# Five-layer graph neural network over 3,125 nodes and 50,000 edges

A Trainium2 kernel in raw Bass, and a series of changes to it. Each change is traced through the code, then its result is given.

For each of 200 pairs, DVE, Pool and ACT build one-hot edge sets in a ring (`next_set`, `rest_set`, `q_first`, `q_next`, `q_rest`), and PE multiplies them into count and weight tiles in PSUM banks 0 to 3. ACT copies each tile into `stage_c` and `stage_w`, and SP stores the finished blocks to DRAM and loads the count blocks back, transposed, into `BLK16`. The layers then run on PE: `aggregate` sums 25 blocks per node tile into `agg`, followed by transposes and weight products, while ACT and DVE write the rows of the next layer. Double buffers are chosen by parity, and counting semaphores such as `s_used`, `s_taken`, `s_blk`, `s_z0` and `s_zD`, some with a starting credit, order the engines.

## The inputs

The reference program's inputs, by name, type and shape:

~~~text
x: float32 [3125, 256]
src: int32 [50000]
dst: int32 [50000]
edge_attr_64: float32 [50000, 64]
edge_weight: float32 [50000]
L0_gnn_W_l1: float32 [256, 256]
L0_gnn_b1: float32 [256]
L0_gnn_W_r1: float32 [256, 256]
L0_gnn_W_l2: float32 [256, 256]
L0_gnn_b2: float32 [256]
L0_gnn_W_r2: float32 [256, 256]
L1_gnn_W: float32 [256, 256]
L1_gnn_b: float32 [256]
L2_gnn_W_message: float32 [320, 256]
L2_gnn_mlp_W0: float32 [256, 256]
L2_gnn_mlp_b0: float32 [256]
L2_gnn_mlp_W1: float32 [256, 256]
L2_gnn_mlp_b1: float32 [256]
L2_gnn_mlp_W2: float32 [256, 256]
L2_gnn_mlp_b2: float32 [256]
L2_gnn_ln_aggr_scale: float32 [256]
L2_gnn_ln_aggr_bias: float32 [256]
L2_gnn_ln_out_scale: float32 [256]
L2_gnn_ln_out_bias: float32 [256]
L3_gnn_W_self: float32 [256, 256]
L3_gnn_W_neigh: float32 [256, 256]
~~~

## The kernel

This version passes the check below. Parts that the changes do not touch are left out, as marked.

~~~python
from contextlib import ExitStack
import numpy as np
import concourse.bass as bass
from concourse import mybir
from concourse.alu_op_type import AluOpType as ALU
F32, F16, BF16, I32 = mybir.dt.float32, mybir.dt.float16, mybir.dt.bfloat16, mybir.dt.int32
ACT = mybir.ActivationFunctionType
AX = mybir.AxisListType
P = 128
N, D, E, DE = 3125, 256, 50000, 64
NT = -(-N // P)
NR = N - (NT - 1) * P
ET = -(-E // P)
ER = E - (ET - 1) * P
EB = -(-ET // P)
G = 16
PER = P // G
NG = NT * PER
GW = NT * G
H = G // 2
HW = GW // 2
SG = P // H
TOPK = 32
PAD_DST = 4095
ZW = 2 * D + 2
SETS = 4 * P
SLOTS = 4
REST_AT = 2 * SETS
Q_AT = REST_AT + SLOTS * SETS
RINGW = (Q_AT + 2 * HW + 4 * GW + 1) // 2
NPAIR = NT // 2
EC = 18
EPAD = ET - 1 + EC
EPIECE = (ET - 1) // (NT - 1)
CR = 2
PH_START, PH_SAGE1, PH_SAGE2, PH_GCN, PH_INTER, PH_MAXK = range(6)
LN_EPS, LN_EPS_INTER = 1e-5, 1e-6
SCALE_CONV = 8 + 1 + 5 + 5
SCALES = SCALE_CONV + 2 * 4 + 1 + 2 * 5
H_SCALE = 2048.0
SB = 5
LOWEST = -3.4e38
PREP_ROWS = 6 + 2 + 5 + 2
PREP_SCAN = PREP_ROWS + 4 + 8 + 4
PREP_STEPS = PREP_SCAN + 8 * 1 + 17 + 3
ROUND = 1.5 * 2.0 ** 23
PE_TABLES = 4 * EB + 2
def build(nc, x, src, dst, edge_attr, edge_weight, w, out):
    ctx = ExitStack()
    with ctx:
        def sb(name, shape, dt):
            return ctx.enter_context(nc.sbuf_tensor(name, shape, dt))
        def sem(name):
            return ctx.enter_context(nc.semaphore(name))
        cnt_dram = nc.dram_tensor("cnt_blocks", (NT * P, NT * P), F16, kind="Internal").ap()
        turned_dram = nc.dram_tensor("turned_blocks", (NT, P, NT * P), F16, kind="Internal").ap()
        wgt_dram = nc.dram_tensor("wgt_blocks", (NT * P, NT * P), F32, kind="Internal").ap()
        ea_dram = nc.dram_tensor("edge_sums", (NT * P, DE), F32, kind="Internal").ap()
        eap_dram = nc.dram_tensor("edge_features_padded", (P, EPAD, DE), F32, kind="Internal").ap()
        XW, ZF = NT * D, -(-NT * ZW // 16) * 8
        BLKF = NT * P
        PREP = 3 * EB * P
        arena = sb("arena", [P, 2 * XW + 2 * ZF + 2 * BLKF], F32)
        def region(at, words):
            return arena[:, at:at + words]
        o_r, o_z0, o_z1, o_blk = XW, 2 * XW, 2 * XW + ZF, 2 * XW + 2 * ZF
        X = region(0, XW).rearrange("p (n d) -> p n d", d=D)
        R_ = region(o_r, XW).rearrange("p (n d) -> p n d", d=D)
        ZH = [region(o, NT * ZW // 2).bitcast(F16) for o in (o_z0, o_z1)]
        ZFULL = [region(o, XW) for o in (o_z0, o_z1)]
# ... lines 71 to 82 left out
        NCOL = EB * P
# ... lines 84 to 98 left out
        def wk(ap, n):
            return ap.rearrange("p (k n) -> p k n", n=n)
# ... lines 101 to 106 left out
        off_n = sb("off_n", [P, NT], F32)
        w_col = sb("w_col", [P, 2, 3], F32)
        e_raw = sb("e_raw", [P, EC, DE], F32)
        e_key = sb("e_key", [P, EC], F32)
        e_sum = sb("e_sum", [P, DE], F32)
        nidx = sb("nidx", [P, 4], F32)
        zeros = sb("zeros", [P, P], BF16)
        ones_row = sb("ones_row", [1, P], F32)
        work = sb("work", [P, 13, D], F32)
        stage_c = [work[:, :, :].rearrange("p a d -> p (a d)")[
            :, b * BLKF // 2:(b + 1) * BLKF // 2].bitcast(F16).rearrange("p (t s) -> p t s", s=GW) for b in range(2)]
        hrow = [work[:, b, :] for b in range(2)]
        hT = [work[:, 2 + b, :] for b in range(2)]
        urow = work[:, 9, :]
        YT, keep1, orow = (work[:, k, :] for k in (1, 3, 4))
        GT = [work[:, 5 + k, :] for k in range(4)]
        irow, inner_row, keep0, cand = (work[:, k, :] for k in (9, 10, 11, 12))
        keep = [keep0, keep1]
        count_scratch = work[:, 8:10, :].rearrange("p a d -> p (a d)")[:, 0:ET]
        mean_row, mean_T = work[:, 7, :], work[:, 10, :]
        small = sb("small", [P, 32], F32)
        bn, mv, sd, rs, eps_outer, eps_inner, mx8 = (small[:, 0:6], small[:, 6:8], small[:, 9:10], small[:, 10:11],
                                                     small[:, 11:12], small[:, 12:13], small[:, 16:24])
        bn_o, mv_o, sd_o, rs_o = small[:, 24:30], small[:, 30:32], small[:, 13:14], small[:, 14:15]
        scale_f = sb("scale", [P, 3, 14], F32)
        scale_i = scale_f[:, :, :].bitcast(I32)
        (conv_scale, conv_back), (top_scale, top_back), (msg_scale, msg_back) = (
            (scale_f[:, k, 8:9], scale_f[:, k, 9:10]) for k in range(3))
        rdeg_conv = sb("rdeg_conv", [P, NT], F32)
        rdeg = sb("rdeg", [P, NT], F32)
        stat = sb("stat", [P, 2, EB], F32)
        scan = work[0:1, 4:8, :].rearrange("o (a b) d -> o a (b d)", a=2)
        tab_f = sb("tab_f", [P, 20, 2], F32)
        tab = sb("tab", [1, 6 * P], I32)
        ea_now = sb("ea_now", [P, P], F32)
        eaT = sb("eaT", [P, P], F32)
        ps = ctx.enter_context(nc.psum_tensor("ps", [P, 8, 512], F32))
        agg = [ps[:, b, :] for b in range(2)]
        tp = [ps[:, 2 + b, 0:D] for b in range(2)]
        mmo = [ps[:, 4 + b, :] for b in range(2)]
        back_ps, tv, mlp_ps, edge_t = ps[:, 3, 0:D], ps[:, 5, 0:D], ps[:, 6, 0:D], ps[:, 7, 0:P]
        conv_t, conv_ps = ps[:, 6, 0:D], ps[:, 7, 0:D]
        own_t, own_ps = ps[:, 4, 0:D], ps[:, 5, 0:D]
        e_ps = ps[:, 6, 0:3 * DE]
        cnt_ps = [ps[:, b, :] for b in range(2)]
        wgt_ps = [ps[:, 2 + b, :] for b in range(2)]
# ... lines 153 to 158 left out
        s_hotS = sem("s_ready")
        s_hotQ = sem("q_ready")
        s_hotP = sem("weighted_s_of_pool_ready")
        s_restS = sem("rest_s_ready")
# ... lines 163 to 212 left out
        s_q = sem("mlp_layer_multiplied")
        s_y = sem("mlp_layer_activated")
        s_g = sem("mlp_layer_added")
        s_tb = sem("mlp_rows_back")
        s_tbfree = sem("mlp_rows_read")
        s_varI = sem("inner_variance_ready")
        s_stdI = sem("inner_deviation_ready")
        s_varO = sem("outer_variance_ready")
        s_stdO = sem("outer_deviation_ready")
        s_wpad = sem("edge_weight_padding_set")
        s_ean = sem("edge_sums_at_hand")
        s_eat = sem("edge_sums_transposed")
        s_eac = sem("edge_transpose_copied")
        s_done = sem("rows_final")
        s_out = sem("output_stored")
        block = ctx.enter_context(nc.Block())
        def wait(e, s, v):
            if not isinstance(v, int):
                e.wait_ge(s, e.snap(v))
            elif v > 0:
                e.wait_ge(s, v)
        def long_loop(e, count):
            return nc.Fori(0, count, engines=[e.engine], hint_back_edge=True)
        def staggered(e, phase, body):
            g0 = NT * phase
            for n in range(2):
                body(n, g0 + n, (g0 + n) % 2, n // 2, True, n > 0, False)
            with e.Fori(0, (NT - 3) // 2) as j:
                for c in range(2):
# ... lines 242 to 254 left out
        def within(n, back):
            return not isinstance(n, int) or 0 <= n - back < NT
        class Chain:
            def __init__(self, e, s):
                self.e, self.s, self.v = e, s, 0
            def __call__(self, ins):
                ins.then_inc(self.s, 1)
                self.v += 1
                self.e.wait_ge(self.s, self.v)
        def drained(e):
            def step(ins):
                e.drain()
            return step
# ... lines 268 to 276 left out
        def one(ap, n):
            return ap[:, n:n + 1] if isinstance(n, int) else ap[:, bass.ds(n, 1)]
        def span(ap, start, width):
            return ap[:, start:start + width] if isinstance(start, int) else ap[:, bass.ds(start, width)]
        def node(ap, n):
            return ap[:, n, :] if isinstance(n, int) else ap[:, bass.ds(n, 1), :].rearrange("p a d -> p (a d)")
        def bounded(v, low, high):
            return nc.s_assert_within(v, low, high, skip_runtime_bounds_check_because="the table is clamped to it")
        def zin(i):
            return i % 2
        def edge_chunks(e, kind, c, chunk):
# ... lines 288 to 294 left out
            with e.Fori(lo, hi, EC) as t:
                k = e.snap(step_of[kind], min_val=0, max_val=1 << 20)
                chunk(k, t)
                e.reg_add(step_of[kind], step_of[kind], 1)
        def next_set(par, part):
            at = par * SETS + part * P
            return ring[:, at:at + P]
        def rest_set(i, part):
            at = REST_AT + i % SLOTS * SETS + part * P
            return ring[:, at:at + P]
        def q_first(par):
            return ring[:, Q_AT + par * HW:Q_AT + (par + 1) * HW]
        def q_next(par):
            at = Q_AT + 2 * HW + par * GW
            return ring[:, at:at + GW]
        def q_rest(par):
            at = Q_AT + 2 * HW + (2 + par) * GW
            return ring[:, at:at + GW]
        step_of = {}
        def pairs_of(e, kind, c, which):
            lo, many = (0, PER) if which == "rest" else (PER, PER) if which == "fixed" else (0, 2 * PER)
            at = c * (2 * PER) + lo
            _, packed = nc.values_load_multi_w_load_instructions(
                tab[0:1, at:at + many] if isinstance(c, int) else tab[0:1, bass.ds(at, many)],
                engines=[kind], min_val=0, max_val=ET * 512 + ET + 1,
                skip_runtime_bounds_check_because="the table is clamped to it")
            return packed
        def high_of(e, v):
            return bounded(e.snap(v >> 9), 0, ET)
        def low_of(e, v):
            return bounded(e.snap(v & 511), 0, ET)
        def end_of(e, v):
            return bounded(e.snap(v & 511), 1, ET + 1)
        def start_walk(e, kind):
            if kind not in step_of:
                step_of[kind] = e.alloc_register("sets")
            e.reg_mov(step_of[kind], 0)
        @block.sync
        def _(sp):
# ... lines 334 to 374 left out
            def store(c, par):
                pad_edges(c)
                wait(sp, s_taken, c * PER + (PER + CR))
                sp.dma_start(cnt_dram[bass.ds(c * P, P), :].rearrange("(t d) (g s) -> (d g) t s", d=H, g=SG),
                             stage_c[par].rearrange("p t (h s) -> p (t h) s", s=HW)).then_inc(s_store_c[par], 16)
                sp.dma_start(wgt_dram[bass.ds(c * P, P), :].rearrange("(t d) (g s) -> (d g) t s", d=H, g=SG),
                             stage_w[par].rearrange("p t (h s) -> p (t h) s", s=HW)).then_inc(s_store_w[par], 16)
# ... lines 382 to 384 left out
            def load_turned(n, par):
                sp.dma_start_transpose(BLK16[par].rearrange("p (b d) -> p b d", d=P),
                                       cnt_dram[bass.ds(n * P, P), :]).then_inc(s_blk[par], 16)
# ... lines 388 to 394 left out
            for b in range(2):
                sp.wait_ge(s_store_c[b], 16 * NPAIR)
                load_turned(b, b)
            for b in range(2):
                keep(b, 0, b)
            store(NT - 1, 0)
            def load_late_weights(turn):
                sp.wait_ge(s_used, 2 * NG + 4)
                if turn == 1:
                    for h, of in enumerate(("L3_gnn_W_neigh", "L3_gnn_W_self")):
                        sp.dma_start(wk(late["W_maxk"], 2 * D)[:, :, h * D:(h + 1) * D],
                                     w[of].rearrange("(k p) n -> p k n", p=P)).then_inc(s_wlate, 16)
                    sp.dma_start(wk(late["W_msg"], D), w["L2_gnn_W_message"][0:D, :].rearrange("(k p) n -> p k n", p=P)
                                 ).then_inc(s_wlate, 16)
                    sp.wait_ge(s_wpad, 1)
                    sp.dma_start(late["W_edge"][0:DE, :], w["L2_gnn_W_message"][D:D + DE, :]).then_inc(s_wlate, 16)
                    return
                if turn == 2:
                    for name, of in (("b_gcn", "L1_gnn_b"), ("s_out", "L2_gnn_ln_out_scale"), ("b_out", "L2_gnn_ln_out_bias")):
                        sp.dma_start(late[name], w[of].rearrange("(o n) -> o n", o=1).broadcast_to([P, D])
                                     ).then_inc(s_wlate, 16)
                    return
                for name, of in (("W_gcn", "L1_gnn_W"), ("mlp0", "L2_gnn_mlp_W0"), ("mlp1", "L2_gnn_mlp_W1"),
                                 ("mlp2", "L2_gnn_mlp_W2")):
                    sp.dma_start(wk(late[name], D), w[of].rearrange("(k p) n -> p k n", p=P)).then_inc(s_wlate, 16)
            start_walk(sp, mybir.EngineType.SP)
            def store_edges(n):
                wait(sp, s_etaken, n + 1)
                sp.dma_start(ea_dram[bass.ds(n * P, P), :], e_sum[:, :]).then_inc(s_store_e, 16)
            for i in range(5):
                def load(n, q, h, par, i=i):
# ... lines 426 to 429 left out
                        def chunk(k, t):
                            wait(sp, s_esplit, k)
                            sp.sem_inc(s_made, 1)
                            sp.dma_start(e_raw[:, :, :], eap_dram[:, bass.ds(t, EC), :]).then_inc(s_eraw, 16)
# ... lines 434 to 445 left out
                    if i == 3:
                        wait(sp, s_eat, n)
                        sp.dma_start(ea_now[:, 0:DE], ea_dram[bass.ds(n * P, P), :]).then_inc(s_ean, 16)
                if i == 0:
                    load(2, 2, 1, 0)
# ... lines 451 to 462 left out
                    keep(NT - 3, NT // 2 - 1, 0)
                    sp.wait_ge(s_store_c[0], 16 * (NPAIR + 1))
                    load(NT - 1, NT - 1, NT // 2, 0)
                    keep(NT - 2, NT // 2 - 1, 1)
# ... lines 467 to 479 left out
            def store_out(n, g, h, par):
                wait(sp, s_done, n + 1)
                sp.dma_start(out[bass.ds(n * P, P), :], node(X, n)).then_inc(s_out, 16)
# ... lines 483 to 488 left out
        def _(pool):
# ... lines 490 to 496 left out
            pool.affine_select(out=ident[:, :], in_=ident[:, :], compare_op=ALU.not_equal, fill=1.0, base=0,
                               pattern=[[-1, P]], channel_multiplier=1).then_inc(s_const, 1)
            pool.iota(iota1[:, :], pattern=[[1, GW]], base=1, channel_multiplier=0,
                      allow_small_or_imprecise_dtypes=True).then_inc(s_const, 1)
            pool.iota(off_g[:, :], pattern=[[GW, NG]], base=0, channel_multiplier=0,
                      allow_small_or_imprecise_dtypes=True).then_inc(s_const, 1)
            pool.iota(off_n[:, :], pattern=[[P, NT]], base=0, channel_multiplier=0,
                      allow_small_or_imprecise_dtypes=True).then_inc(s_const, 1)
            pool.iota(nidx[:, :].rearrange("p (b k) -> p b k", k=2), pattern=[[2 * P, 2], [1, 2]], base=0,
                      channel_multiplier=2,
                      allow_small_or_imprecise_dtypes=True).then_inc(s_const, 1)
            pool.memset(zeros[:, :], 0.0).then_inc(s_const, 1)
            pool.memset(ea_now[:, :], 0.0)
            pool.memset(eps_outer, LN_EPS).then_inc(s_const, 1)
            pool.memset(eps_inner, LN_EPS_INTER).then_inc(s_const, 1)
            pool.memset(ones_row[:, :], 1.0).then_inc(s_const, 1)
            pool.memset(ring[:, REST_AT + (SLOTS - 1) * SETS:REST_AT + SLOTS * SETS], 0.0)
            pool.memset(col[:, :, 0:1], 0.0).then_inc(s_const, 1)
            pool.memset(late["W_edge"], 0.0).then_inc(s_wpad, 1)
            pool.memset(ZH[0].rearrange("p (n k) -> p n k", k=ZW)[:, :, 2 * D:2 * D + 2], 1.0).then_inc(s_ones, 1)
            pool.wait_ge(s_rs, 1)
            chain(pool.tensor_scalar(h_all, rs_all, H_SCALE, None, ALU.mult))
            pool.tensor_tensor(shift_all, nmean_all, h_all, ALU.mult).then_inc(s_rs, 1)
            pool.wait_ge(s_prep, PREP_STEPS)
            pool.wait_ge(s_prep_pe, PE_TABLES + 2)
            def second(n):
                wait(pool, s_z0, n + 1 + CR)
                pool.sem_inc(s_made, 1)
                pool.tensor_tensor(span(ZH[0], n * ZW + D, D), own_row, span(ZH[0], n * ZW, D), ALU.subtract
                                   ).then_inc(s_z2, 1)
            def weigh_pair(c, i, v):
# ... lines 528 to 533 left out
                for k in range(3):
                    m = pool.tensor_scalar(next_set(par, k + 1), next_set(par, 0), w[:, k:k + 1], 1.0,
                                           ALU.mult, ALU.mult)
                m.then_inc(s_hotP, 1)
            with long_loop(pool, NT) as c:
                packed = pairs_of(pool, mybir.EngineType.Pool, c, "fixed")
# ... lines 540 to 543 left out
            def mlp_sums(n):
                for l in range(3):
                    wait(pool, s_y, n * 3 + (l + 1))
                    pool.tensor_tensor(GT[l + 1], GT[l], YT, ALU.add).then_inc(s_g, 1)
# ... lines 548 to 550 left out
        def _(act):
# ... lines 552 to 555 left out
            def take(c, par, t):
                wait(act, s_used, (c * PER + t) * 2 + 6)
                act.activation(stage_c[par][:, t, :], cnt_ps[t % 2][:, 0:GW], ACT.Copy)
                act.activation(stage_w[par][:, t, :], wgt_ps[t % 2][:, 0:GW], ACT.Copy).then_inc(s_taken, 1)
            def weigh_pair(c, i, v):
                n, par = c * PER + i, i % 2
                k_reg = step_of[mybir.EngineType.Activation]
                with act.Fori(high_of(act, v), end_of(act, v)) as t:
# ... lines 564 to 566 left out
                    act.activation(rest_set(i, 3), rest_set(i, 0), ACT.Copy,
                                   scale=one(col[:, C_W2, :], t)).then_inc(s_restA, 1)
                    act.reg_add(k_reg, k_reg, 1)
            def first_rows(n):
# ... lines 571 to 575 left out
                act.activation(own_row, node(X, n), ACT.Relu, bias=one(shift_all, n),
                               scale=one(h_all, n)).then_inc(s_zD, 1)
            def first_part(n):
                wait(act, s_zD, n + 1 + CR)
                act.activation(span(ZH[0], n * ZW, D), own_row, ACT.Copy).then_inc(s_z0, 1)
            def own_copy(n):
                wait(act, s_ownT, n + 1)
                act.activation(ownT, own_t, ACT.Copy, scale=1.0 / H_SCALE).then_inc(s_ownC, 1)
            def own_take(n):
                wait(act, s_ownM, n + 1)
                act.activation(node(R_, n), own_ps, ACT.Copy).then_inc(s_own, 1)
            def chunk(c, half, par):
                packed = pairs_of(act, mybir.EngineType.Activation, c, "rest")
                for i in range(PER):
                    weigh_pair(c, i, packed[i])
                    if i == 1:
                        wait(act, s_store_c[par], half * 16)
                        wait(act, s_store_w[par], half * 16)
                    if i:
# ... lines 595 to 611 left out
            act.wait_ge(s_mean, 1)
            act.activation(nmean_all, row_sum, ACT.Copy, scale=-1.0 / D).then_inc(s_mean, 1)
            act.wait_ge(s_mean, 2)
            for n in range(NT):
# ... lines 616 to 618 left out
            act.wait_ge(s_var, 1)
            act.activation(sd_all, sq_all, ACT.Sqrt, bias=eps_outer, scale=1.0 / D).then_inc(s_std, 1)
            act.wait_ge(s_prep, PREP_STEPS)
            start_walk(act, mybir.EngineType.Activation)
# ... lines 623 to 628 left out
            def deviation(k, eps=eps_outer):
                wait(act, s_var, k + 1)
                act.activation(sd, mv[:, 1:2], ACT.Sqrt, bias=eps).then_inc(s_std, 1)
            def copy_transpose(g, par):
                wait(act, s_tp, g + 1 + CR)
                wait(act, s_mm, g - 1 + CR)
                act.activation(hT[par], tp[par], ACT.Relu).then_inc(s_hT, 1)
            def first_z(n, g, par, z, scale=1.0):
                wait(act, s_mm, g + 1 + CR)
                act.activation(span(z, n * ZW, D), mmo[par][:, 0:D], ACT.Copy, scale=scale).then_inc(s_z0, 1)
            def row_phase(phase, z, ln, ahead=None):
                g0 = NT * phase
                if ahead:
# ... lines 642 to 653 left out
            def copy_conv(n):
                wait(act, s_moT, n + 1)
                wait(act, s_conv, n)
                act.activation(mean_T, conv_t, ACT.Copy, scale=1.0 / H_SCALE).then_inc(s_moC, 1)
            def sage1(n, g, par, half, at0, at1, at2):
                if at1:
# ... lines 660 to 668 left out
            def whole_z(n, g, par):
                wait(act, s_mm, g + 1 + CR)
                act.activation(span(ZFULL[0], n * D, D), mmo[par][:, 0:D], ACT.Copy).then_inc(s_z0, 1)
            row_phase(PH_SAGE2, whole_z, 1)
            act.wait_ge(s_scale, SCALES)
            start_walk(act, mybir.EngineType.Activation)
            def cast_edges(k, t):
                wait(act, s_eraw, k * 16 + 16)
                wait(act, s_eused, k)
                act.activation(e_part[:, :, 0, :], e_raw[:, :, :], ACT.Copy).then_inc(s_epart, 1)
                wait(act, s_erest, k + 1)
                act.activation(e_part[:, :, 1, :], e_raw[:, :, :], ACT.Copy).then_inc(s_epart, 1)
            row_phase(PH_GCN, lambda n, g, par: first_z(n, g, par, ZH[1], msg_scale), NT + 1,
                      ahead=lambda n: edge_chunks(act, mybir.EngineType.Activation, n, cast_edges))
            g0 = NT * PH_INTER
            def message_rows(n, par):
                wait(act, s_agg, n + (NT * 3 + 1 + CR))
                wait(act, s_inner, n)
                act.activation(irow, agg[par][:, 0:D], ACT.Relu, scale=msg_back).then_inc(s_aggfree, 1)
            def edge_copy(n):
                wait(act, s_eat, n + 1)
                act.activation(eaT[:, :], edge_t, ACT.Copy, scale=msg_scale).then_inc(s_eac, 1)
            def inner_deviation(n):
                wait(act, s_varI, n + 1)
                act.activation(sd, mv[:, 1:2], ACT.Sqrt, bias=eps_inner).then_inc(s_stdI, 1)
            def outer_deviation(n, k):
                wait(act, s_varO, n * 2 + (k + 1))
                act.activation(sd_o, mv_o[:, 1:2], ACT.Sqrt, bias=(eps_inner, eps_outer)[k]).then_inc(s_stdO, 1)
            def inner_rows(n):
                wait(act, s_tv, n + 1)
                for k in range(2):
                    a = act.activation(GT[0][:, k * P:(k + 1) * P], tv[:, k * P:(k + 1) * P], ACT.Identity,
                                       bias=mlp_col[:, 4, k:k + 1], scale=mlp_col[:, 3, k:k + 1])
                a.then_inc(s_g0, 1)
            def mlp(n, l):
# ... lines 704 to 708 left out
            def transpose_out(n):
                wait(act, s_tp, n + (g0 + 1 + CR))
                wait(act, s_mm, n + (g0 + CR))
                act.activation(hT[0], tp[0], ACT.Relu).then_inc(s_hT, 1)
            def take_top(n, par):
# ... lines 714 to 716 left out
                act.activation(keep[par], mmo[0][:, 0:D], ACT.Copy, scale=top_scale)
                act.activation(node(R_, n), mmo[0][:, D:2 * D], ACT.Copy).then_inc(s_z0, 1)
            def inter(n, h, par):
                if within(n, 1):
# ... lines 721 to 743 left out
        def _(dve):
# ... lines 745 to 794 left out
            def tiles_under(into, row, n, op):
                chain(dve.tensor_scalar(count_scratch, ps[:, row, 0:ET], nidx[:, n:n + 1], 0.0, op, ALU.add,
                                        accum_out=into))
# ... lines 798 to 835 left out
            def edge_rows(into, t, s_S):
                return dve.tensor_scalar(into, iota1[:, 0:P], one(col[:, C_S, :], t), None, ALU.is_equal
                                         ).then_inc(s_S, 1)
            def edge_cols(n, into, wide, t, s_Q):
                dve.tensor_scalar(into, iota1[:, 0:wide], one(off_g, n), one(col[:, C_Q, :], t),
                                  ALU.add, ALU.is_equal).then_inc(s_Q, 1)
            def hot_pair(c, i, v, fixed_):
                n, par = c * PER + i, i % 2
                k_reg = step_of[mybir.EngineType.DVE]
                wait(dve, s_used, n * 2 + 1)
                edge_cols(n, q_first(par), HW, high_of(dve, fixed_), s_hotQ)
                u = low_of(dve, fixed_)
                wait(dve, s_used, n * 2 + 2)
                edge_rows(next_set(par, 0), u, s_hotS)
                dve.reg_add(room, k_reg, 1)
                with dve.Fori(high_of(dve, v), end_of(dve, v)) as t:
                    wait(dve, s_restused, dve.snap(room, min_val=1, max_val=1 << 20))
                    edge_rows(rest_set(i, 0), t, s_restS)
                    dve.tensor_scalar(rest_set(i, 1), iota1[:, 0:P], one(col[:, C_S, :], t), one(col[:, C_W0, :], t),
                                      ALU.is_equal, ALU.mult)
                    edge_cols(n, q_rest(par), GW, t, s_restQ)
                    dve.reg_add(k_reg, k_reg, 1)
                    dve.reg_add(room, k_reg, 2)
                edge_cols(n, q_next(par), GW, u, s_hotQ)
            with long_loop(dve, NT) as c:
                packed = pairs_of(dve, mybir.EngineType.DVE, c, "both")
                for i in range(PER):
                    hot_pair(c, i, packed[i], packed[PER + i])
            chain = drained(dve)
            dve.sem_inc(s_aggfree, CR)
            def spread():
                dve.bn_aggr(mv, bn).then_inc(s_var, 1)
            def scaled(rows_, into, k):
                wait(dve, s_std, k + 1)
                chain(dve.reciprocal(rs, sd))
                return dve.tensor_scalar(into, rows_, mv[:, 0:1], rs, ALU.subtract, ALU.mult)
            def norm(rows_, into, k):
                chain(dve.bn_stats(bn, rows_))
                spread()
                dve.drain()
                return scaled(rows_, into, k)
            def hrow_free(g):
                wait(dve, s_tp, g - 1 + CR)
            def second_part(n, g, par, scale):
                wait(dve, s_z0, g + 1 + CR)
                return dve.scalar_tensor_tensor(out=span(ZH[1], n * ZW + D, D), in0=mmo[par][:, 0:D], scalar=scale,
                                                in1=span(ZH[1], n * ZW, D), op0=ALU.mult, op1=ALU.subtract)
            def agg_read(q):
                wait(dve, s_agg, q + 1 + CR)
            def agg_done():
                dve.sem_inc(s_aggfree, 1)
            def sage_post(n, g, par):
                second_part(n, g, par, conv_scale)
                dve.tensor_tensor(node(R_, n), mmo[par][:, D:2 * D], b_early[:, 1, :], ALU.add).then_inc(s_zD, 1)
# ... lines 890 to 915 left out
            def across(k, many, pe_steps):
                dve.wait_ge(s_scale_pe, pe_steps)
                step(dve.tensor_reduce(scale_f[0:1, k, 10:10 + many],
                                       ps[0:1, 7, 0:many * P].rearrange("p (m c) -> p m c", c=P), AX.X, ALU.max))
            def powers(k, t):
                c, i = scale_f[:, k], scale_i[:, k]
                step(dve.tensor_scalar(c[:, 6:7], t, 1e-30, None, ALU.max))
                step(dve.tensor_scalar(i[:, 7:8], i[:, 6:7], 23, None, ALU.arith_shift_right))
                step(dve.tensor_scalar(i[:, 8:9], i[:, 7:8], -1.0, 260.0, ALU.mult, ALU.add))
                step(dve.tensor_scalar(i[:, 9:10], i[:, 7:8], -6.0, None, ALU.add))
                step(dve.tensor_scalar(i[:, 8:10], i[:, 8:10], 23, None, ALU.logical_shift_left))
# ... lines 927 to 934 left out
            def conv_scales():
                across(0, 2, 1)
                dve.wait_ge(s_scale_pe, 2)
                step(dve.scalar_tensor_tensor(out=bias_c[:, 0:1], in0=ps[:, 7, 2 * P:2 * P + 1], scalar=2.0 * D,
                                              in1=bias_c[:, 0:1], op0=ALU.mult, op1=ALU.add))
                step(dve.tensor_tensor(bias_c[:, 0:1], ps[:, 7, 2 * P + 1:2 * P + 2], bias_c[:, 0:1], ALU.mult))
                powers(0, bias_c[:, 0:1])
                assert step.v == SCALE_CONV
            dve.wait_ge(s_own, NT)
            dve.wait_ge(s_store_c[1], 16 * NPAIR)
            dve.sem_inc(s_row, NT)
            def mean(n, g, par):
                agg_read(g - NT)
                a = agg[1 - par]
                chain(dve.tensor_scalar(one(rdeg, n), a[:, D:D + 1], 1.0, None, ALU.max))
                chain(dve.reciprocal(one(rdeg, n), one(rdeg, n)))
                wait(dve, s_moT, n)
                dve.tensor_scalar(mean_row, a[:, 0:D], one(rdeg, n), None, ALU.mult).then_inc(s_mo, 1)
                agg_done()
            def convolved(n, g, par):
                if isinstance(n, int) and n == 0:
                    dve.wait_ge(s_store_c[0], 16 * (NPAIR + 1))
                wait(dve, s_conv, n + 1)
                hrow_free(g)
# ... lines 959 to 978 left out
            def post_sage2(n, g, par):
                wait(dve, s_z0, g + 1 + CR)
                dve.sem_inc(s_zD, 1)
# ... lines 982 to 985 left out
            def late_largest():
                across(1, 2, 3)
# ... lines 988 to 1003 left out
            def post_gcn(n, g, par):
                second_part(n, g, par, msg_scale).then_inc(s_zD, 1)
            start_walk(dve, mybir.EngineType.DVE)
            def split_edges(c):
# ... lines 1008 to 1039 left out
                def pick(from_):
                    if t:
                        dve.max(out=mx8, in_=from_)
                def strike(from_):
                    if t:
                        dve.match_replace(out=cand, in_to_replace=mx8, in_values=from_, imm_value=LOWEST)
# ... lines 1046 to 1123 left out
        def _(pe):
# ... lines 1125 to 1131 left out
            def transpose_rows_of(a, from_):
                for c in range(EB):
                    pe.transpose(ps[:, a % 4, c * P:(c + 1) * P], from_[:, c, :], ident[:, :]).then_inc(s_prep_pe, 1)
# ... lines 1135 to 1151 left out
            start_walk(pe, mybir.EngineType.PE)
            def product(bank, wide, rows_, cols, start=False):
                return pe.matmul(bank[:, 0:wide], rows_, cols, start=start, stop=True, skip_group_check=True)
            def build_pair(c, i, v):
                n, par = c * PER + i, i % 2
                counts, weights = cnt_ps[par], wgt_ps[par]
                k_reg = step_of[mybir.EngineType.PE]
                wait(pe, s_taken, n + 1)
                wait(pe, s_hotQ, n * 2 + 1)
                product(counts, HW, rest_set(i - 1, 0), q_first(par), start=True)
                product(weights, HW, rest_set(i - 1, 1), q_first(par), start=True)
                product(weights, HW, rest_set(i - 1, 2), q_first(par))
                product(weights, HW, rest_set(i - 1, 3), q_first(par)).then_inc(s_used, 1)
                with pe.Fori(high_of(pe, v), end_of(pe, v)):
                    k = pe.snap(k_reg, min_val=0, max_val=1 << 20)
                    wait(pe, s_restQ, k + 1)
                    product(counts, GW, rest_set(i, 0), q_rest(par))
                    product(weights, GW, rest_set(i, 1), q_rest(par))
                    wait(pe, s_restA, k + 1)
                    product(weights, GW, rest_set(i, 2), q_rest(par))
                    product(weights, GW, rest_set(i, 3), q_rest(par)).then_inc(s_restused, 1)
                    pe.reg_add(k_reg, k_reg, 1)
                wait(pe, s_hotQ, n * 2 + 2)
                product(counts, GW, next_set(par, 0), q_next(par))
                wait(pe, s_hotP, n + 1)
                product(weights, GW, next_set(par, 1), q_next(par))
                product(weights, GW, next_set(par, 2), q_next(par))
                product(weights, GW, next_set(par, 3), q_next(par)).then_inc(s_used, 1)
            def own_transpose(n):
                wait(pe, s_zD, n + 1 + CR)
                for k in range(2):
                    m = pe.transpose(own_t[:, k * P:(k + 1) * P], own_row[:, k * P:(k + 1) * P], ident[:, :])
                m.then_inc(s_ownT, 1)
            def own_multiply(n):
                wait(pe, s_ownC, n + 1)
                wait(pe, s_own, n)
                pe.matmul(own_ps, ones_row[0:1, :], b_early[0:1, 0, :], start=True, stop=False)
                for k in range(2):
                    m = pe.matmul(own_ps, ownT[:, k * P:(k + 1) * P], W_early[:, 0, k, D:2 * D], start=False,
                                  stop=(k == 1))
                m.then_inc(s_ownM, 1)
# ... lines 1193 to 1218 left out
            def aggregate(i, n, q, h, par, b0, b1):
                if b0 == 0:
                    wait(pe, s_blk[par], h * 16 + 16)
                    wait(pe, s_aggfree, q - 1 + CR)
                for b in range(b0, b1):
                    if i == 2:
                        m = pe.matmul(agg[par][:, 0:D], BLK32[par][:, b * P:(b + 1) * P],
                                      ZFULL[0][:, b * D:(b + 1) * D], start=(b == 0), stop=(b == NT - 1),
                                      skip_group_check=True)
                        continue
                    for part, wide in ((1, D + (i == 0)), (0, D)):
                        m = pe.matmul(agg[par][:, 0:wide], BLK16[par][:, b * P:(b + 1) * P],
                                      ZH[zin(i)][:, b * ZW + part * D:b * ZW + part * D + wide],
                                      start=(b == 0 and part == 1), stop=(b == NT - 1 and part == 0),
                                      skip_group_check=True)
                if b1 == NT:
                    m.then_inc(s_agg, 1)
            def z_ready(phase):
                for s in (s_z0, s_zD):
                    pe.wait_ge(s, NT * (phase + 1) + CR)
            def begun_early(i, b0, b1, n=0):
                q = NT * i + n
                for s in (s_z0, s_zD):
                    pe.wait_ge(s, NT * i + b1 + CR)
                aggregate(i, n, q, q // 2, q % 2, b0, b1)
# ... lines 1244 to 1256 left out
            def row_layer(i, W, c0, c1, beside=None, early=None, late_step=None):
                phase = i + 1
                q0, g0 = NT * i, NT * phase
                if beside:
                    beside(0)
                z_ready(i)
                aggregate(i, 0, q0, q0 // 2, q0 % 2, NT - 1, NT)
                if early:
                    early()
                def body(n, q, h, par):
                    if late_step and isinstance(n, int) and n == NT - 1:
                        late_step()
                    aggregate(i, n, q, h, par, 0, c0)
                    if beside:
                        beside(n)
                    transpose_rows(q + (NT - 1), par)
                    aggregate(i, n, q, h, par, c0, c1)
                    multiply(q + (NT - 1), par, W)
                    aggregate(i, n, q, h, par, c1, NT)
                tiles(pe, i, body, first=1, peel=1 if late_step else 0)
                g = g0 + NT - 1
                begun_early(phase, 0, 12)
                transpose_rows(g, g % 2)
                begun_early(phase, 12, 18)
                multiply(g, g % 2, W)
                begun_early(phase, 18, NT - 1)
# ... lines 1283 to 1288 left out
            def conv_multiply(n):
                wait(pe, s_moC, n + 1)
                wait(pe, s_row, n + NT)
                for k in range(2):
                    m = pe.matmul(conv_ps, mean_T[:, k * P:(k + 1) * P], W_early[:, 0, k, 0:D], start=(k == 0),
                                  stop=(k == 1))
                m.then_inc(s_conv, 1)
            def sage1(n, g, par, half, at0, at1, at2):
                cuts = [0, 9, 14, 17, 21, NT]
                first = isinstance(n, int)
                steps = [lambda: (spread_row(12, 0) if first and n == 1 else None,
                                  conv_transpose(n - 1) if at1 else None),
                         lambda: (pe.wait_ge(s_scale, 14) if first and n == 1 else None,
                                  conv_multiply(n - 1) if at1 else None),
                         lambda: transpose_rows(g - 2, par) if at2 else None,
                         lambda: multiply(g - 2, par, W_early[:, 1]) if at2 else None,
                         lambda: None]
                ahead = [0, 6, 12, 14, 16, 16] if first and n == NT else [16, 18, 20, 21, 22, NT - 1]
                for k, step in enumerate(steps):
                    if at0:
                        aggregate(0, n, n, half, 1 - par, cuts[k], cuts[k + 1])
                    elif ahead[k] < ahead[k + 1]:
                        begun_early(1, ahead[k], ahead[k + 1])
                    step()
                if first and n == 0:
                    turn_largest(8, ((0, 4), (0, 5)))
            def turn_largest(steps, cols):
                pe.wait_ge(s_scale, steps)
                for j, (k, c) in enumerate(cols):
                    m = pe.matmul(ps[0:1, 7, j * P:(j + 1) * P], scale_f[:, k, c:c + 1], ident[:, :],
                                  start=True, stop=True, skip_group_check=True)
                m.then_inc(s_scale_pe, 1)
            def spread_row(steps, k):
                pe.wait_ge(s_scale, steps)
                pe.matmul(ps[:, 7, 2 * P:2 * P + 2], ones_row[0:1, :], scale_f[0:1, k, 10:12],
                          start=True, stop=True, skip_group_check=True).then_inc(s_scale_pe, 1)
            z_ready(0)
            pe.wait_ge(s_z2, NT)
            pe.wait_ge(s_ones, 1)
            staggered(pe, PH_SAGE1, sage1)
            pe.wait_ge(s_wlate, 16 * 11)
            def late_largest():
                turn_largest(SCALE_CONV + 8, ((1, 4), (2, 4)))
            def late_spread():
                spread_row(SCALE_CONV + 9, 1)
            row_layer(1, wk(late["W_gcn"], D), 19, 23, early=late_largest, late_step=late_spread)
            start_walk(pe, mybir.EngineType.PE)
            row_layer(2, wk(late["W_msg"], D), 12, 18, beside=edge_walk)
            pe.wait_ge(s_wpad, 1)
            i = 3
            q0, g0 = NT * i, NT * PH_INTER
            maxk_w = wk(late["W_maxk"], 2 * D)
            def edges_in(n):
                wait(pe, s_ean, n * 16 + 16)
                wait(pe, s_eac, n)
                pe.transpose(edge_t, ea_now[:, :], ident[:, :]).then_inc(s_eat, 1)
            def edges_add(n, par):
                wait(pe, s_eac, n + 1)
                pe.matmul(agg[par][:, 0:D], eaT[:, :], late["W_edge"], start=False, stop=False,
                          skip_group_check=True)
            def inner_transpose(n):
                wait(pe, s_inner, n + 1)
                wait(pe, s_g0, n)
                for k in range(2):
                    m = pe.transpose(tv[:, k * P:(k + 1) * P], inner_row[:, k * P:(k + 1) * P], ident[:, :])
                m.then_inc(s_tv, 1)
            def mlp_layer(n, l):
                if l == 0:
# ... lines 1357 to 1360 left out
                W = wk(late[f"mlp{l}"], D)
# ... lines 1362 to 1431 left out
_WEIGHTS = ["L0_gnn_W_l1", "L0_gnn_b1", "L0_gnn_W_r1", "L0_gnn_W_l2", "L0_gnn_b2", "L0_gnn_W_r2", "L1_gnn_W",
# ... lines 1433 to 1435 left out
_INPUTS = ["x", "src", "dst", "edge_attr_64", "edge_weight"] + _WEIGHTS
def kernel(**inputs):
# ... lines 1438 to 1441 left out
    for name in _INPUTS:
        arrays["in_" + name] = np.ascontiguousarray(inputs[name])
        a = arrays["in_" + name]
        aps[name] = nc.dram_tensor("in_" + name, a.shape, mybir.dt.from_np(a.dtype), kind="ExternalInput").ap()
    out = nc.dram_tensor("out_0", (N, D), F32, kind="ExternalOutput").ap()
# ... lines 1447 to 1450 left out
~~~

## The check

Each version is built for the chip and then run in the instruction-level simulator with its race detector on. The run must end, and the outputs must be finite and agree with the reference within bounds. A version can fail by a data race (a PSUM bank conflict among them), a semaphore race, a deadlock, NaN or inf, wrong values, a read of memory that it has not written, or a refusal by the build. The simulator fills memory that was never written with NaN and refuses most reads of bytes that still belong to an earlier tile.

## Change 1, to the kernel above

~~~diff
--- before.py
+++ after.py
@@ -139,7 +139,7 @@
         tab_f = sb("tab_f", [P, 20, 2], F32)
         tab = sb("tab", [1, 6 * P], I32)
         ea_now = sb("ea_now", [P, P], F32)
-        eaT = sb("eaT", [P, P], F32)
+        eaT = sb("eaT", [DE, P], F32)
         ps = ctx.enter_context(nc.psum_tensor("ps", [P, 8, 512], F32))
         agg = [ps[:, b, :] for b in range(2)]
         tp = [ps[:, 2 + b, 0:D] for b in range(2)]
@@ -219,7 +219,6 @@
         s_stdI = sem("inner_deviation_ready")
         s_varO = sem("outer_variance_ready")
         s_stdO = sem("outer_deviation_ready")
-        s_wpad = sem("edge_weight_padding_set")
         s_ean = sem("edge_sums_at_hand")
         s_eat = sem("edge_sums_transposed")
         s_eac = sem("edge_transpose_copied")
@@ -406,7 +405,6 @@
                                      w[of].rearrange("(k p) n -> p k n", p=P)).then_inc(s_wlate, 16)
                     sp.dma_start(wk(late["W_msg"], D), w["L2_gnn_W_message"][0:D, :].rearrange("(k p) n -> p k n", p=P)
                                  ).then_inc(s_wlate, 16)
-                    sp.wait_ge(s_wpad, 1)
                     sp.dma_start(late["W_edge"][0:DE, :], w["L2_gnn_W_message"][D:D + DE, :]).then_inc(s_wlate, 16)
                     return
                 if turn == 2:
@@ -512,7 +510,6 @@
             pool.memset(ones_row[:, :], 1.0).then_inc(s_const, 1)
             pool.memset(ring[:, REST_AT + (SLOTS - 1) * SETS:REST_AT + SLOTS * SETS], 0.0)
             pool.memset(col[:, :, 0:1], 0.0).then_inc(s_const, 1)
-            pool.memset(late["W_edge"], 0.0).then_inc(s_wpad, 1)
             pool.memset(ZH[0].rearrange("p (n k) -> p n k", k=ZW)[:, :, 2 * D:2 * D + 2], 1.0).then_inc(s_ones, 1)
             pool.wait_ge(s_rs, 1)
             chain(pool.tensor_scalar(h_all, rs_all, H_SCALE, None, ALU.mult))
@@ -687,7 +684,7 @@
                 act.activation(irow, agg[par][:, 0:D], ACT.Relu, scale=msg_back).then_inc(s_aggfree, 1)
             def edge_copy(n):
                 wait(act, s_eat, n + 1)
-                act.activation(eaT[:, :], edge_t, ACT.Copy, scale=msg_scale).then_inc(s_eac, 1)
+                act.activation(eaT[:, :], edge_t[0:DE, :], ACT.Copy, scale=msg_scale[0:DE, :]).then_inc(s_eac, 1)
             def inner_deviation(n):
                 wait(act, s_varI, n + 1)
                 act.activation(sd, mv[:, 1:2], ACT.Sqrt, bias=eps_inner).then_inc(s_stdI, 1)
@@ -847,6 +844,7 @@
                 u = low_of(dve, fixed_)
                 wait(dve, s_used, n * 2 + 2)
                 edge_rows(next_set(par, 0), u, s_hotS)
+                edge_cols(n, q_next(par), GW, u, s_hotQ)
                 dve.reg_add(room, k_reg, 1)
                 with dve.Fori(high_of(dve, v), end_of(dve, v)) as t:
                     wait(dve, s_restused, dve.snap(room, min_val=1, max_val=1 << 20))
@@ -856,7 +854,6 @@
                     edge_cols(n, q_rest(par), GW, t, s_restQ)
                     dve.reg_add(k_reg, k_reg, 1)
                     dve.reg_add(room, k_reg, 2)
-                edge_cols(n, q_next(par), GW, u, s_hotQ)
             with long_loop(dve, NT) as c:
                 packed = pairs_of(dve, mybir.EngineType.DVE, c, "both")
                 for i in range(PER):
@@ -1162,6 +1159,12 @@
                 product(weights, HW, rest_set(i - 1, 1), q_first(par), start=True)
                 product(weights, HW, rest_set(i - 1, 2), q_first(par))
                 product(weights, HW, rest_set(i - 1, 3), q_first(par)).then_inc(s_used, 1)
+                wait(pe, s_hotQ, n * 2 + 2)
+                product(counts, GW, next_set(par, 0), q_next(par))
+                wait(pe, s_hotP, n + 1)
+                product(weights, GW, next_set(par, 1), q_next(par))
+                product(weights, GW, next_set(par, 2), q_next(par))
+                product(weights, GW, next_set(par, 3), q_next(par)).then_inc(s_used, 1)
                 with pe.Fori(high_of(pe, v), end_of(pe, v)):
                     k = pe.snap(k_reg, min_val=0, max_val=1 << 20)
                     wait(pe, s_restQ, k + 1)
@@ -1171,12 +1174,6 @@
                     product(weights, GW, rest_set(i, 2), q_rest(par))
                     product(weights, GW, rest_set(i, 3), q_rest(par)).then_inc(s_restused, 1)
                     pe.reg_add(k_reg, k_reg, 1)
-                wait(pe, s_hotQ, n * 2 + 2)
-                product(counts, GW, next_set(par, 0), q_next(par))
-                wait(pe, s_hotP, n + 1)
-                product(weights, GW, next_set(par, 1), q_next(par))
-                product(weights, GW, next_set(par, 2), q_next(par))
-                product(weights, GW, next_set(par, 3), q_next(par)).then_inc(s_used, 1)
             def own_transpose(n):
                 wait(pe, s_zD, n + 1 + CR)
                 for k in range(2):
@@ -1334,7 +1331,6 @@
             row_layer(1, wk(late["W_gcn"], D), 19, 23, early=late_largest, late_step=late_spread)
             start_walk(pe, mybir.EngineType.PE)
             row_layer(2, wk(late["W_msg"], D), 12, 18, beside=edge_walk)
-            pe.wait_ge(s_wpad, 1)
             i = 3
             q0, g0 = NT * i, NT * PH_INTER
             maxk_w = wk(late["W_maxk"], 2 * D)
@@ -1344,7 +1340,7 @@
                 pe.transpose(edge_t, ea_now[:, :], ident[:, :]).then_inc(s_eat, 1)
             def edges_add(n, par):
                 wait(pe, s_eac, n + 1)
-                pe.matmul(agg[par][:, 0:D], eaT[:, :], late["W_edge"], start=False, stop=False,
+                pe.matmul(agg[par][:, 0:D], eaT[:, :], late["W_edge"][0:DE, :], start=False, stop=False,
                           skip_group_check=True)
             def inner_transpose(n):
                 wait(pe, s_inner, n + 1)
~~~

The change trims the `edges_add` operands to `DE` rows, drops `s_wpad` and its padding, and moves the `q_next` comparison and `next_set` products ahead of the `rest_set` loops. Two things are to be checked: whether all of a pair's products are complete when `s_used` reaches the count awaited in `take`, and whether `edges_add` reads only written rows of `eaT` and `late["W_edge"]`.

`build_pair` adds 2 to `s_used` per pair, 400 in all, and `sp.wait_ge(s_used, 2 * NG + 4)` needs 404, so the count starts with at least 4. Pair n's second increment then reaches 2n + 6, which is the count in `take`: `(c * PER + t) * 2 + 6`, its only wait. That increment now rides on the last `next_set` product, ahead of `pe.Fori(high_of(pe, v), end_of(pe, v))`, whose trips still run `product(counts, GW, rest_set(i, 0), q_rest(par))`. There are 391 sets and 200 `next_set` turns, so at least 191 sets pass through that loop.

For pair 0, ACT is released at 6 and reads `cnt_ps[0]` while PE may still have loop products for bank 0, held only by `s_restQ`. A PE write and an ACT read share one bank on all partitions with no order. The Trainium skill's PSUM page names this a collision error; the copied tile can also lack those products.

At the second place, `edge_copy` writes all 64 rows of `eaT`, and the `s_wlate` count of 11 transfers covers `late["W_edge"][0:DE, :]`. That place holds.

Verdict: it fails with a data race.

Result: the version failed with a data race.

~~~text
PsumBankConflict: PSUM bank conflict (core 0): Activation READ(ps) and the earlier PE WRITE(ps) both use PSUM bank 0, partitions 0-31, and nothing orders them: the earlier instruction is PE instruction #41 and engine Activation is only synchronized with PE instructions through #40. Two engines may not access one 2048-byte PSUM bank within the same 32-partition quadrant at the same time, reads included and whether or not their bytes overlap (here partitions 0-127 on PE and 0-127 on Activation): the bank is one single-ported RAM per partition and the hardware does not arbitrate. On trn2 the NEFF runs to completion and NRT reports TRAINIUM_NC_ERROR_TYPE_PSUM_COLLISION (NRT_EXEC_COMPLETED_WITH_ERR, code 1004), a colliding read can return corrupted data and a colliding Activation or DVE write is mostly dropped; measured for every pairing of a PE write, an Activation read or write and a DVE read or write in one block, clean across quadrants and across banks. Order the two with a semaphore wait, or put them on different banks. (neuron-cc's scheduler fences such pairs, in a pass concourse does not run; Tile serializes the accesses to each PSUM bank.)
[cut]
~~~

## Change 2, to the kernel above

~~~diff
--- before.py
+++ after.py
@@ -1307,8 +1307,6 @@
                 for k, step in enumerate(steps):
                     if at0:
                         aggregate(0, n, n, half, 1 - par, cuts[k], cuts[k + 1])
-                    elif ahead[k] < ahead[k + 1]:
-                        begun_early(1, ahead[k], ahead[k + 1])
                     step()
                 if first and n == 0:
                     turn_largest(8, ((0, 4), (0, 5)))
@@ -1334,8 +1332,8 @@
             row_layer(1, wk(late["W_gcn"], D), 19, 23, early=late_largest, late_step=late_spread)
             start_walk(pe, mybir.EngineType.PE)
             row_layer(2, wk(late["W_msg"], D), 12, 18, beside=edge_walk)
-            pe.wait_ge(s_wpad, 1)
             i = 3
+            z_ready(i)
             q0, g0 = NT * i, NT * PH_INTER
             maxk_w = wk(late["W_maxk"], 2 * D)
             def edges_in(n):
~~~

The change removes the `begun_early` calls from `sage1` and, before the layer with `i = 3`, replaces PE's wait on `s_wpad` with `z_ready(i)`. Two things are to be checked: whether every block of layer 1's first aggregation still reaches `agg` before `row_layer` counts it on `s_agg`, and whether `s_z0` and `s_zD` reach the counts of `z_ready(3)` without later PE work.

In `sage1`, `ahead` gave `begun_early` blocks 0 to 15 at n = 25 and 16 to 23 at the next step. For this first aggregation, `row_layer(1, ...)` itself issues only `aggregate(i, 0, q0, q0 // 2, q0 % 2, NT - 1, NT)`, block 24 of tile q = 25. With the calls gone, blocks 0 to 23 of that tile are never summed and `start=(b == 0 and part == 1)` is never true for it.

The call with `b0 == 0` also carried the waits. For q = 25, par is 1 and h is 12, so it awaited `s_blk[1]` at 12 * 16 + 16 = 208. PE's last wait on that semaphore before block 24 is now for tile 23 of layer 0, h = 11, count 192. `z_ready(1)` awaits only `s_z0` and `s_zD` at 52. The block 24 matmul therefore reads `BLK16[1]` while the thirteenth load may still be writing it. This unordered read is met at the matmul itself, before any wrong sum can be compared.

At the second place, `z_ready(3)` awaits 102. `row_layer(2, ...)` has already issued `multiply(g, g % 2, W)` for g = 99, the last row both counts need, so that wait can pass.

Verdict: it fails with a data race.

Result: the version failed with a data race.

~~~text
RaceCondition: Single-core race (core 0)
READ(arena) without proper synchronization with prior op WRITE(arena) that updates block_loaded1 to 208, but this READ only waited on block_loaded1 >= 192. The prior op is SDMA packets on HWDGE queue of SP (qSPDynamicHW) engines 0,1,2,3,4,5,6,7,8,9,10,11,12,13,14,15 (#176 on engine 0).
Prior Instruction I-346 :  SP DMACopy out=[dt.float16@arena_set+57728:[[64128, 128], [1, 3200]], R64[SP_bcreg0_lo:SP_bcreg0_hi]] in=[dt.float16@turned_blocks_set:R[SP_tmp_344][[3200, 128], [1, 3200]], R64[SP_bcreg0_lo:SP_bcreg0_hi]] queue=qSPDynamicHW mode=Copy oob_is_err=True cce_op=AluOpType.bypass single_packet=False ant_dge_precooked=True  update:S[block_loaded1]+=16
[cut]
~~~

## Change 3, to the kernel above

~~~diff
--- before.py
+++ after.py
@@ -139,7 +139,7 @@
         tab_f = sb("tab_f", [P, 20, 2], F32)
         tab = sb("tab", [1, 6 * P], I32)
         ea_now = sb("ea_now", [P, P], F32)
-        eaT = sb("eaT", [P, P], F32)
+        eaT = sb("eaT", [DE, P], F32)
         ps = ctx.enter_context(nc.psum_tensor("ps", [P, 8, 512], F32))
         agg = [ps[:, b, :] for b in range(2)]
         tp = [ps[:, 2 + b, 0:D] for b in range(2)]
@@ -219,7 +219,6 @@
         s_stdI = sem("inner_deviation_ready")
         s_varO = sem("outer_variance_ready")
         s_stdO = sem("outer_deviation_ready")
-        s_wpad = sem("edge_weight_padding_set")
         s_ean = sem("edge_sums_at_hand")
         s_eat = sem("edge_sums_transposed")
         s_eac = sem("edge_transpose_copied")
@@ -406,7 +405,6 @@
                                      w[of].rearrange("(k p) n -> p k n", p=P)).then_inc(s_wlate, 16)
                     sp.dma_start(wk(late["W_msg"], D), w["L2_gnn_W_message"][0:D, :].rearrange("(k p) n -> p k n", p=P)
                                  ).then_inc(s_wlate, 16)
-                    sp.wait_ge(s_wpad, 1)
                     sp.dma_start(late["W_edge"][0:DE, :], w["L2_gnn_W_message"][D:D + DE, :]).then_inc(s_wlate, 16)
                     return
                 if turn == 2:
@@ -512,7 +510,6 @@
             pool.memset(ones_row[:, :], 1.0).then_inc(s_const, 1)
             pool.memset(ring[:, REST_AT + (SLOTS - 1) * SETS:REST_AT + SLOTS * SETS], 0.0)
             pool.memset(col[:, :, 0:1], 0.0).then_inc(s_const, 1)
-            pool.memset(late["W_edge"], 0.0).then_inc(s_wpad, 1)
             pool.memset(ZH[0].rearrange("p (n k) -> p n k", k=ZW)[:, :, 2 * D:2 * D + 2], 1.0).then_inc(s_ones, 1)
             pool.wait_ge(s_rs, 1)
             chain(pool.tensor_scalar(h_all, rs_all, H_SCALE, None, ALU.mult))
@@ -687,7 +684,7 @@
                 act.activation(irow, agg[par][:, 0:D], ACT.Relu, scale=msg_back).then_inc(s_aggfree, 1)
             def edge_copy(n):
                 wait(act, s_eat, n + 1)
-                act.activation(eaT[:, :], edge_t, ACT.Copy, scale=msg_scale).then_inc(s_eac, 1)
+                act.activation(eaT[:, :], edge_t[0:DE, :], ACT.Copy, scale=msg_scale[0:DE, :]).then_inc(s_eac, 1)
             def inner_deviation(n):
                 wait(act, s_varI, n + 1)
                 act.activation(sd, mv[:, 1:2], ACT.Sqrt, bias=eps_inner).then_inc(s_stdI, 1)
@@ -847,6 +844,7 @@
                 u = low_of(dve, fixed_)
                 wait(dve, s_used, n * 2 + 2)
                 edge_rows(next_set(par, 0), u, s_hotS)
+                edge_cols(n, q_next(par), GW, u, s_hotQ)
                 dve.reg_add(room, k_reg, 1)
                 with dve.Fori(high_of(dve, v), end_of(dve, v)) as t:
                     wait(dve, s_restused, dve.snap(room, min_val=1, max_val=1 << 20))
@@ -856,7 +854,6 @@
                     edge_cols(n, q_rest(par), GW, t, s_restQ)
                     dve.reg_add(k_reg, k_reg, 1)
                     dve.reg_add(room, k_reg, 2)
-                edge_cols(n, q_next(par), GW, u, s_hotQ)
             with long_loop(dve, NT) as c:
                 packed = pairs_of(dve, mybir.EngineType.DVE, c, "both")
                 for i in range(PER):
@@ -1334,7 +1331,6 @@
             row_layer(1, wk(late["W_gcn"], D), 19, 23, early=late_largest, late_step=late_spread)
             start_walk(pe, mybir.EngineType.PE)
             row_layer(2, wk(late["W_msg"], D), 12, 18, beside=edge_walk)
-            pe.wait_ge(s_wpad, 1)
             i = 3
             q0, g0 = NT * i, NT * PH_INTER
             maxk_w = wk(late["W_maxk"], 2 * D)
@@ -1344,7 +1340,7 @@
                 pe.transpose(edge_t, ea_now[:, :], ident[:, :]).then_inc(s_eat, 1)
             def edges_add(n, par):
                 wait(pe, s_eac, n + 1)
-                pe.matmul(agg[par][:, 0:D], eaT[:, :], late["W_edge"], start=False, stop=False,
+                pe.matmul(agg[par][:, 0:D], eaT[:, :], late["W_edge"][0:DE, :], start=False, stop=False,
                           skip_group_check=True)
             def inner_transpose(n):
                 wait(pe, s_inner, n + 1)
~~~

The change trims `eaT` and the `late["W_edge"]` operand to `DE` rows, drops `s_wpad` with its padding, and moves the `q_next` comparison in `hot_pair` ahead of the `rest_set` loop. Two things are to be checked: whether PE has finished reading `q_next(par)` when the earlier write starts, and whether `edges_add` reads only written rows and loses no nonzero term.

In `hot_pair`, DVE passes `wait(dve, s_used, n * 2 + 2)` before it writes `next_set(par, 0)`, and the moved `edge_cols` follows that line. `s_used` carries an offset of 4, seen in `2 * NG + 4` against two increments per pair, so 2n + 2 is the second increment of pair n - 2. That pair has the same `par`, because PER is 8, and the increment sits on its last product from `q_next(par)`. Matmuls complete in program order by the Trainium skill's TensorE page, so every read of the old `q_next(par)` is over. `s_hotQ` still counts `q_first` and then `q_next`, so PE's `wait(pe, s_hotQ, n * 2 + 2)` covers the new write.

`edge_copy` writes all 64 rows of `eaT` from `edge_t[0:DE, :]`, and `edges_add` awaits `s_eac` at n + 1. Rows 0 to 63 of `late["W_edge"]` come from one of the 11 transfers behind `pe.wait_ge(s_wlate, 16 * 11)`. Pool sets `ea_now` to zero and SP loads only `ea_now[:, 0:DE]`, so transposed rows 64 to 127 were zero. Dropping them loses no term, and the unpadded weight rows are not read.

Verdict: it passes the check.

Result: the version passed the check.

## Change 4, on top of change 3

~~~diff
--- before.py
+++ after.py
@@ -844,7 +844,6 @@
                 u = low_of(dve, fixed_)
                 wait(dve, s_used, n * 2 + 2)
                 edge_rows(next_set(par, 0), u, s_hotS)
-                edge_cols(n, q_next(par), GW, u, s_hotQ)
                 dve.reg_add(room, k_reg, 1)
                 with dve.Fori(high_of(dve, v), end_of(dve, v)) as t:
                     wait(dve, s_restused, dve.snap(room, min_val=1, max_val=1 << 20))
@@ -854,6 +853,7 @@
                     edge_cols(n, q_rest(par), GW, t, s_restQ)
                     dve.reg_add(k_reg, k_reg, 1)
                     dve.reg_add(room, k_reg, 2)
+                edge_cols(n, q_next(par), GW, u, s_hotQ)
             with long_loop(dve, NT) as c:
                 packed = pairs_of(dve, mybir.EngineType.DVE, c, "both")
                 for i in range(PER):
@@ -1304,8 +1304,6 @@
                 for k, step in enumerate(steps):
                     if at0:
                         aggregate(0, n, n, half, 1 - par, cuts[k], cuts[k + 1])
-                    elif ahead[k] < ahead[k + 1]:
-                        begun_early(1, ahead[k], ahead[k + 1])
                     step()
                 if first and n == 0:
                     turn_largest(8, ((0, 4), (0, 5)))
@@ -1332,6 +1330,7 @@
             start_walk(pe, mybir.EngineType.PE)
             row_layer(2, wk(late["W_msg"], D), 12, 18, beside=edge_walk)
             i = 3
+            z_ready(i)
             q0, g0 = NT * i, NT * PH_INTER
             maxk_w = wk(late["W_maxk"], 2 * D)
             def edges_in(n):
~~~

The change returns the `q_next` comparison to after the `rest_set` loop, removes the `begun_early` calls from `sage1`, and adds `z_ready(i)` before the layer with `i = 3`. Two things are to be checked: whether the counts awaited by `z_ready(3)` are reached without later PE work, and whether layer 1's first aggregation still opens its group and sums every block before `s_agg` counts it.

`z_ready(3)` awaits `s_z0` and `s_zD` at 25 * 4 + 2 = 102, which takes row 24 of the GCN phase, g = 99. `row_layer(2, ...)` issues `multiply(g, g % 2, W)` for that g in its tail, ahead of the new line. ACT's `first_z` waits on `s_mm` and DVE's `post_gcn` on `s_z0`, so both counts arrive without later PE work. The first place holds.

In `aggregate`, the matmul that opens a group needs `b == 0`, and the waits on `s_blk[par]` and `s_aggfree` stand under `if b0 == 0:`. For layer 1, tile q = 25, the `b0 == 0` call came from `begun_early(1, ahead[k], ahead[k + 1])` with `ahead` starting at 0. What is left for this tile is `aggregate(i, 0, q0, q0 // 2, q0 % 2, NT - 1, NT)`, with b0 = 24.

That call skips `wait(pe, s_blk[par], h * 16 + 16)`, here 208 on `s_blk[1]`. PE last awaited 192 there, for tile 23 of layer 0. Its matmul reads `BLK16[1]` with the thirteenth load unordered against it. The group is also never opened and lacks 24 of 25 blocks, but the unordered read comes before any result can be compared.

Verdict: it fails with a data race.

Result: the version failed with a data race.

~~~text
RaceCondition: Single-core race (core 0)
READ(arena) without proper synchronization with prior op WRITE(arena) that updates block_loaded1 to 208, but this READ only waited on block_loaded1 >= 192. The prior op is SDMA packets on HWDGE queue of SP (qSPDynamicHW) engines 0,1,2,3,4,5,6,7,8,9,10,11,12,13,14,15 (#176 on engine 0).
Prior Instruction I-345 :  SP DMACopy out=[dt.float16@arena_set+57728:[[64128, 128], [1, 3200]], R64[SP_bcreg0_lo:SP_bcreg0_hi]] in=[dt.float16@turned_blocks_set:R[SP_tmp_343][[3200, 128], [1, 3200]], R64[SP_bcreg0_lo:SP_bcreg0_hi]] queue=qSPDynamicHW mode=Copy oob_is_err=True cce_op=AluOpType.bypass single_packet=False ant_dge_precooked=True  update:S[block_loaded1]+=16
[cut]
~~~

## Change 5, on top of change 3

~~~diff
--- before.py
+++ after.py
@@ -844,7 +844,6 @@
                 u = low_of(dve, fixed_)
                 wait(dve, s_used, n * 2 + 2)
                 edge_rows(next_set(par, 0), u, s_hotS)
-                edge_cols(n, q_next(par), GW, u, s_hotQ)
                 dve.reg_add(room, k_reg, 1)
                 with dve.Fori(high_of(dve, v), end_of(dve, v)) as t:
                     wait(dve, s_restused, dve.snap(room, min_val=1, max_val=1 << 20))
@@ -854,6 +853,7 @@
                     edge_cols(n, q_rest(par), GW, t, s_restQ)
                     dve.reg_add(k_reg, k_reg, 1)
                     dve.reg_add(room, k_reg, 2)
+                edge_cols(n, q_next(par), GW, u, s_hotQ)
             with long_loop(dve, NT) as c:
                 packed = pairs_of(dve, mybir.EngineType.DVE, c, "both")
                 for i in range(PER):
@@ -938,7 +938,8 @@
                 powers(0, bias_c[:, 0:1])
                 assert step.v == SCALE_CONV
             dve.wait_ge(s_own, NT)
-            dve.wait_ge(s_store_c[1], 16 * NPAIR)
+            for par in range(2):
+                dve.wait_ge(s_store_c[par], 16 * ((NT + 1 - par) // 2))
             dve.sem_inc(s_row, NT)
             def mean(n, g, par):
                 agg_read(g - NT)
~~~

The change returns the `q_next` comparison to after the `rest_set` loop and makes DVE await `s_store_c` for both parities before incrementing `s_row`. Two things are to be checked: whether each awaited count equals the stores that parity receives, and whether SP can issue the last `stage_c[0]` store without anything DVE does after the new wait.

With NT = 25, `16 * ((NT + 1 - par) // 2)` is 16 * 13 = 208 for parity 0 and 16 * 12 = 192 for parity 1. SP's waits on `16 * NPAIR` show twelve stores of each parity, and `store(NT - 1, 0)` adds the thirteenth of parity 0, the count SP itself awaits as `16 * (NPAIR + 1)`. Each store adds 16, so both awaited values are exact totals and can be reached.

`store(NT - 1, 0)` awaits `s_taken` at 24 * 8 + 10 = 202, which ACT's `take` raises. The last `take` awaits `s_used` at 199 * 2 + 6 = 404, the end of PE's pair 199. DVE's share of that pair lies in `long_loop(dve, NT)`, which precedes the new wait in DVE's program. What DVE does next, `dve.sem_inc(s_row, NT)`, feeds `conv_multiply` on PE, after the pairs are built. The store lies upstream of the wait, so no circle forms.

In `build_pair`, PE's rest loop needs only `s_restQ` and `s_restA`; it frees DVE through `s_restused`. In `hot_pair`, DVE then writes `q_next(par)` and raises `s_hotQ` to 2n + 2, which PE awaits before that product.

Verdict: it passes the check.

Result: the version passed the check.
